# A change to a kernel

A Trainium2 kernel in raw Bass. Each change is traced through the code before it is run; then its result is given, and at the end why.

## The inputs

From the reference program:

~~~python
kernel_name = 'mk_adj_resnorm_d4_adj_64_3a7f29'
~~~

The reference program's inputs, by name, type and shape:

~~~text
x: float32 [3327, 64]
adj: float32 [3327, 3327]
L0_gnn_W: float32 [2, 128, 64]
L1_gnn_t: float32 [1]
L2_gnn_weight: float32 [64, 64]
L2_gnn_bias: float32 [64]
L3_gnn_W: float32 [64, 64]
L3_gnn_Theta: float32 [64, 64]
L3_gnn_Wq: float32 [64, 64]
L3_gnn_bq: float32 [64]
L3_gnn_Wv: float32 [64, 64]
L3_gnn_bv: float32 [64]
~~~

## The kernel

This version passes the check below. Parts that the changes do not touch are left out, as marked.

~~~python
from contextlib import ExitStack
import concourse.bass as bass
import numpy as np
from concourse import mybir
F32 = mybir.dt.float32
BF16 = mybir.dt.bfloat16
I16 = mybir.dt.int16
I8 = mybir.dt.int8
F8 = mybir.dt.float8e4
ALU = mybir.AluOpType
ACT = mybir.ActivationFunctionType
X = mybir.AxisListType.X
RMAX = bass.bass_isa.ReduceOp.max
RADD = bass.bass_isa.ReduceOp.add
N = 3327
D = 64
P = 128
NB = (N + P - 1) // P
NP = NB * P
# ... lines 20 to 23 left out
BANK = 512
# ... lines 25 to 30 left out
MID = HB // 2
LO, HI = slice(0, D), slice(D, P)
# ... lines 33 to 41 left out
for _it in range(2):
    PASSES += [(f"{s}{_it}", NB) for s in ("edge", "att", "cos", "down", "up")]
BASE = {}
_n = 0
for _name, _count in PASSES:
    BASE[_name] = _n
    _n += _count
EARLY = BASE["edge0"]
# ... lines 50 to 62 left out
def place(row):
    return 2 * (row % HB) + row // HB
def part_of_row(name, k):
    row = NB - 1 - k if name.startswith("decay") else EARLY_ORDER[name][k]
    return [row % HB in range(HB)[c] for c in CHUNKS].index(True)
def last_early_use(slot):
    order, _ = EARLY_PLACES["ode"]
    return BASE["ode"] + max(k for k in range(NB) if order[k % EARLY_RING] == slot)
EARLY_PLACES = early_places()
LATE_SLOTS = 8
HALF_HOMES = (7, 4)
HALF_RING = 2 * len(HALF_HOMES)
KEPT_BLOCKS = RING
CHUNKS = [slice(0, 4), slice(4, 8), slice(8, HB)]
PARTS = [slice(2 * c.start, 2 * c.stop) for c in CHUNKS]
CHUNK_COLS = [slice(c.start * P, c.stop * P) for c in CHUNKS]
EDGE_ORDER = [h * HB + b for c in CHUNKS for h in range(2) for b in range(HB)[c]]
EARLY_ORDER = {"hop0": EDGE_ORDER, "hop1": EDGE_ORDER[::-1], "ode": EDGE_ORDER}
PART_ORDER = {"hop0": (2, 1, 0), "hop1": (0, 1, 2), "ode": (2, 1, 0)}
EARLY_AT = {0: 7, 1: 6, 2: 4}
EARLY_LNS = 6
EDGE_CHUNK = [[EDGE_ORDER[k] % HB in range(HB)[c] for c in CHUNKS].index(True) for k in range(NB)]
KEPT_ROWS = [HB - 2, NB - 2, HB - 1, NB - 1]
OTHER_ROWS = [r for r in range(NB) if r not in KEPT_ROWS]
ROW_ORDER = {"edge": EDGE_ORDER, "att": list(range(NB)), "cos": OTHER_ROWS + KEPT_ROWS, "down": KEPT_ROWS + OTHER_ROWS,
# ... lines 88 to 93 stand in the diff
    last.update({4: EARLY - 1, 5: EARLY - 1, 6: last_early_use(5), 7: last_early_use(6)})
    count, places, resident = {s: 0 for s in range(LATE_SLOTS)}, {}, {}
    for name, _ in PASSES:
        if BASE[name] < EARLY:
            continue
        kind = name[:-1]
        for k, row in enumerate(ROW_ORDER[kind]):
            if kind == "down" and row in resident:
                slot, free = resident[row], None
            else:
                slot = min(HOMES[kind], key=lambda s: last[s])
                free = last[slot] + 1
                count[slot] += 1
            last[slot] = BASE[name] + k
            places[name, k] = slot, count[slot], free
            if kind == "cos" and row in KEPT_ROWS:
                resident[row] = slot
    return places
LATE_PLACES = late_places()
def piece_place(name, k, c):
    if name.startswith("att"):
        return (4 * k + c) % 3, 3
    return ((0, 2), (1, 2), (2, 5), (0, 3))[c] if k % 2 == 0 else ((1, 3), (2, 3), (0, 3), (1, 3))[c]
def thresholds(it):
    base = THETA0 + (1.0 - np.exp(-LAM * it)) * (THETA_MAX - THETA0)
    return float(base), float(min(base, 0.8)), float(min(base, 0.7))
def build_program(nc, adj, adj_t, x_nodes, early_weights, late_weights, rows, bq, consts, decay_consts, x_kept, out):
    ctx = ExitStack()
    with ctx:
        def sb(name, cols, dt):
            return ctx.enter_context(nc.sbuf_tensor(name, [P, cols], dt))
        def sem(name):
            return ctx.enter_context(nc.semaphore(name))
        slots = [sb(f"slot{i}", NP, F32) for i in range(RING)]
        arena = sb("arena", NB * NP // 4, F32)
# ... lines 129 to 131 left out
        pairs = sb("pairs", 2 * NP, F32)
        prod = [pairs[:, i * NP:(i + 1) * NP] for i in range(2)]
        agg_f = pairs[:, 0:HALF]
        col_rows = pairs[:, HALF:HALF + 2 * SUM_COLS]
        xw = sb("xw", NB * D, F32)
        cur = sb("cur", NB * D, F32)
        hats = sb("hats", NP + HALF, F32)
# ... lines 139 to 150 left out
        att_prod = prod + [work(NP)]
# ... lines 152 to 154 left out
        decay_rows = pairs[:, HALF + NP:HALF + NP + 2 * P]
        half_slots = [early_slots[s][:, i * HALF:(i + 1) * HALF] for s in HALF_HOMES for i in range(2)]
        support3 = query.bitcast(BF16)[:, 0:NB * 3 * D]
        nbr = [pairs[:, HALF + i * QUART:HALF + (i + 1) * QUART].bitcast(BF16) for i in range(4)]
        decay = [pairs[:, HALF + (4 + i) * QUART:HALF + (5 + i) * QUART] for i in range(2)]
        tri = decay_b[:, 0:P]
        rest_tri = decay_b[:, P:2 * P]
        start_bits = decay_b[:, 2 * P:3 * P]
        late_slots = slots + [hat_left, pairs[:, HALF + 2 * BANK:HALF + 2 * BANK + NP], early_slots[5], early_slots[6]]
        turned = [hat_right.bitcast(I16), agg_f.bitcast(I16)]
        wt = sb("wt", len(LATE_WEIGHTS) * P, F32)
        early_wt = hats[:, 0:len(EARLY_WEIGHTS) * P]
        W = {n: t[:, i * P:(i + 1) * P] for names, t in ((EARLY_WEIGHTS, early_wt), (LATE_WEIGHTS, wt))
             for i, n in enumerate(names)}
        rowt = sb("rowt", D + 2, F32)
        value_bias, query_bias, decay_bias = rowt[:, 0:D], rowt[:, D:D + 1], rowt[:, D + 1:D + 2]
        cst = sb("cst", 2 * P + 2 * NB, F32)
        ident, twice = cst[:, 0:P], cst[:, P:2 * P]
        real, not_real = cst[:, 2 * P:2 * P + NB], cst[:, 2 * P + NB:2 * P + 2 * NB]
        ident_b = sb("ident_b", P, BF16)
        comp_b = sb("comp_b", NB, BF16)
        zeros_b = sb("zeros_b", P, BF16)
        ones_b = sb("ones_b", BANK, BF16)
# ... lines 178 to 186 stand in the diff
        rowsum = sb("rowsum", 3, F32)
        cut = sb("cut", 2, F32)
        eps_t = sb("eps_t", 1, F32)
        ps = ctx.enter_context(nc.psum_tensor("ps", [P, 8 * BANK], F32))
        def bank(b, cols=BANK, at=0):
            return ps[:, b * BANK + at:b * BANK + at + cols]
        def node_psum(first):
            return blocks3(ps[:, first * BANK:first * BANK + NB * D])
        def per_node(t):
            return t.unsqueeze(2).to_broadcast([P, NB, D])
        def per_feature(t):
            return t.unsqueeze(1).to_broadcast([P, NB, D])
        def pieces3(t, c):
            return t[:, 0:NP].rearrange("p (h n) -> p h n", h=2)[:, :, c * PIECE:(c + 1) * PIECE]
        def pieces_psum(buf):
            return ps[:, 2 * buf * BANK:2 * (buf + 1) * BANK].rearrange("p (h n) -> p h n", h=2)[:, :, 0:PIECE]
        def turned_sums(t):
            at = 4 * BANK + t * P if t < MID else 6 * BANK + (t - MID) * P if t < 2 * MID else 4 * BANK + MID * P
            return ps[:, at:at + P]
        def halves(t):
            return t.rearrange("p (h n) -> p h n", h=2)
        def interleaved(t):
            return t.rearrange("p (n h) -> p h n", h=2)
        def chunk_of(c):
            return slice(8 * c, min(8 * c + 8, NB))
# ... lines 212 to 215 left out
        def early_psum(c):
            at = EARLY_AT[c] * BANK
            return ps[:, at:at + (CHUNKS[c].stop - CHUNKS[c].start) * P]
# ... lines 219 to 255 left out
        part_folded = sem("part_folded")
        part_centred = sem("part_centred")
        part_squared = sem("part_squared")
        part_var = sem("part_var")
        part_sd = sem("part_sd")
        part_ready = sem("part_ready")
        part_turned = sem("part_turned")
        part_xt = sem("part_xt")
        part_value = sem("part_value")
        struct_sq = sem("struct_sq")
        struct_done = sem("struct_done")
        query_f32 = sem("query_f32")
        shift_ready = sem("shift_ready")
        hat_ready = sem("hat_ready")
        hat_psum = sem("hat_psum")
        hat_copied = sem("hat_copied")
        comp_ready = sem("comp_ready")
        mask_psum = sem("mask_psum")
        right_ready = sem("right_ready")
        query_half = sem("query_half")
        piece_ready = sem("piece_ready")
        piece_read = sem("piece_read")
        negmax_ready = sem("negmax_ready")
        exp_done = sem("exp_done")
# ... lines 280 to 285 stand in the diff
        colsum_t = sem("colsum_t")
        part_max = sem("part_max")
        all_max = sem("all_max")
        part_sum = sem("part_sum")
        all_sum = sem("all_sum")
        soft_bias = sem("soft_bias")
        norm_sq = sem("norm_sq")
        norm_rt = sem("norm_rt")
        deg_sq = sem("deg_sq")
        deg_rt = sem("deg_rt")
        down_ready = sem("down_ready")
        up_ready = sem("up_ready")
        value_ready = sem("value_ready")
        down_evac = sem("down_evac")
        agg_psum = sem("agg_psum")
        edeg_read = sem("edeg_read")
        turned_psum = sem("turned_psum")
        turned_sbuf = sem("turned_sbuf")
        up_pruned = sem("up_pruned")
        out_ready = sem("out_ready")
        stored = sem("stored")
        block = ctx.enter_context(nc.Block())
        def place_of(name, k):
            if name.startswith("decay"):
                n = BASE[name] - BASE["decay0"] + k
                return half_slots[n % HALF_RING], half_loaded[n % HALF_RING], n // HALF_RING + 1
            if BASE[name] < EARLY:
# ... lines 313 to 315 left out
            slot, loads, _ = LATE_PLACES[name, k]
            return late_slots[slot], slot_loaded[slot], loads
        def landed(eng, name, k):
            slot, loaded, loads = place_of(name, k)
            eng.wait_ge(loaded, loads * 16)
            return slot
        def slot_of(name, k):
            return place_of(name, k)[0]
        def products_of(name):
            return att_prod if name.startswith("att") else prod
        @block.sync
        def _(sp):
            sp.dma_start(xw[:, :], x_nodes).then_inc(x_loaded, 16)
            def early_constants():
                sp.dma_start(cst[:, :], consts).then_inc(const_loaded, 16)
                sp.dma_start(early_wt, early_weights).then_inc(const_loaded, 16)
            def late_constants():
                sp.dma_start(wt[:, :], late_weights).then_inc(late_loaded, 16)
                sp.dma_start(rowt[:, 0:D], rows).then_inc(late_loaded, 16)
                sp.dma_start(rowt[:, D:D + 2], bq).then_inc(late_loaded, 16)
                sp.dma_start(decay_rows, decay_consts).then_inc(late_loaded, 16)
            def early_stream(name):
                for k in range(EARLY_RING if name in RESIDENT else 0, NB):
                    row = EARLY_ORDER[name][k]
                    if name == "hop0" and k == 2:
                        early_constants()
                    sp.wait_ge(block_done, BASE[name] + k + 1)
                    slot, loaded, _ = place_of(name, k)
                    sp.dma_start(slot[:, :], adj_t[row * P:(row + 1) * P, :]).then_inc(loaded, 16)
            def decay_stream(q, ks):
                for k in ks:
                    n = q * NB + k
                    free = last_early_use(HALF_HOMES[n // 2]) if n < HALF_RING else BASE["decay0"] + n - HALF_RING
                    sp.wait_ge(block_done, EARLY_RING + free + 1)
                    dst, loaded, _ = place_of(f"decay{q}", k)
                    src = halves(adj_t[(NB - 1 - k) * P:(NB - k) * P, :])[:, :, q * QUART:(q + 1) * QUART]
                    sp.dma_start(halves(dst), src).then_inc(loaded, 16)
            def late_stream(name, source, first=0, last=NB):
                kind, it = name[:-1], int(name[-1])
                for k, row in enumerate(ROW_ORDER[kind]):
                    home, _, free = LATE_PLACES[name, k]
# ... lines 357 to 362 stand in the diff
                        sp.wait_ge(decay_used, 4 + 2 * NB)
                    if kind == "down" and home == 4 and k < 6:
                        sp.wait_ge(piece_read, (2 * it + 2) * NB * 4 + 5)
                    if kind == "down" and home == 5 and k < 6:
                        sp.wait_ge(pruned, it * PRUNES + NB)
                        sp.wait_ge(product_free, (2 * it + 2) * NB + 2)
                    slot, loaded, _ = place_of(name, k)
                    sp.dma_start(slot[:, :], source[row * P:(row + 1) * P, :]).then_inc(loaded, 16)
            early_stream("hop0")
            late_constants()
            early_stream("hop1")
            early_stream("ode")
            decay_stream(0, range(NB))
            ahead = 6
            for j in range(ahead):
                decay_stream(1, range(NB)[4 * j:4 * j + 4])
                late_stream("edge0", adj, first=j, last=j + 1)
            decay_stream(1, range(4 * ahead, NB))
            for it in range(2):
                late_stream(f"edge{it}", adj, first=0 if it else ahead)
                if it == 0:
                    sp.wait_ge(part_ready, 3)
                    sp.dma_start(x_kept, cur[:, :]).then_inc(kept, 16)
                    sp.wait_ge(kept, 16)
                    sp.sem_inc(kept_read, 1)
                late_stream(f"att{it}", adj)
                late_stream(f"cos{it}", adj)
                late_stream(f"down{it}", adj)
                if it == 1:
                    sp.wait_ge(down_ready, 4)
                    sp.dma_start(xw[:, :], x_kept).then_inc(kept, 16)
                late_stream(f"up{it}", adj_t)
            for c in range(3):
                sp.wait_ge(out_ready, c + 1)
                sp.dma_start(out[:, PARTS[c], :], of_part(cur[:, :], c))\
                    .then_inc(stored, 16)
            sp.wait_ge(stored, 3 * 16)
        @block.gpsimd
        def _(pool):
            pool.memset(zeros_b[:, :], 0.0).then_inc(consts_made, 1)
            pool.memset(ones_b[:, :], 1.0).then_inc(consts_made, 1)
# ... lines 404 to 409 stand in the diff
                pool.wait_ge(part_sum, r + 1)
# ... lines 411 to 416 stand in the diff
            pe.sem_inc(block_done, EARLY_RING)
            pe.sem_inc(piece_read, 5)
            pe.sem_inc(product_free, 2)
            pe.sem_inc(decay_used, 4)
            def mm(o, l, r, start=True, stop=True):
                return pe.matmul(o, l, r, start=start, stop=stop, skip_group_check=True)
            def aggregate(name, k, source):
                slot = landed(pe, name, k)
                at = place(EARLY_ORDER[name][k]) * D
                last_block = k == NB - 1
                for c in PART_ORDER[name]:
                    for o, w in HALF_CHUNKS[c:c + 1 + c // 2]:
                        for h in range(2):
                            last = mm(ps[h * D:(h + 1) * D, o:o + w], source[:, at:at + D],
                                      slot[:, h * HALF + o:h * HALF + o + w], start=k == 0)
                    if last_block and c != PART_ORDER[name][2]:
                        last.then_inc(agg_part, 1)
                last.then_inc(block_done, 1)
            def gather(name, k, source, slot):
                row = ROW_ORDER[name[:-1]][k]
                for o, w in HALF_CHUNKS:
                    for h in range(2):
                        last = mm(ps[h * D:(h + 1) * D, o:o + w], source[:, place(row) * D:(place(row) + 1) * D],
                                  slot[:, h * HALF + o:h * HALF + o + w], start=k == 0)
# ... lines 441 to 532 left out
            for q in range(2):
# ... lines 534 to 540 left out
                def own_bits(k, c, q=q, marks=marks):
                    if c == 0:
                        pe.wait_ge(block_done, BASE[f"decay{q}"] + k + 1 + EARLY_RING)
# ... lines 544 to 547 left out
                def step(k, last_block=False, q=q, marks=marks, own_bits=own_bits):
                    dw = decay[k % 2].bitcast(BF16)
                    for c, (o, w) in enumerate(QUART_CHUNKS):
# ... lines 551 to 557 left out
                        at = place(NB - 1 - k) * 3 * D
                        for third in range(3):
                            for s in range(2):
                                last = mm(ps[s * D:(s + 1) * D, (4 + 2 * q + c) * BANK:(4 + 2 * q + c) * BANK + w],
                                          support3[:, at + third * D:at + (third + 1) * D],
# ... lines 563 to 578 left out
                    if q == 1 and k == 3:
                        fold_part(0, None, agg_cols[0], 1)
                    elif q == 1 and k == 10:
                        turn_part(0, 0, cur)
                    elif q == 1 and k == 12:
                        value_part(0, 0)
            def product(name, left, right):
                g = PRODUCTS.index(name)
                it, sums = g // 2, name.startswith("att")
                for b in (6, 7):
                    mm(bank(b), zeros_b[:, :], ones_b[:, :])
                def piece(k, c):
                    buf, ago = piece_place(name, k, c)
                    row = ROW_ORDER[name[:-1]][k]
                    if not sums and k == 0:
                        pe.wait_ge(right_ready, 2 * it + (1 if c == 0 else 2))
                    pe.wait_ge(piece_read, (g * NB + k) * 4 + c + 1 - ago + 5)
                    for h, side in enumerate((LO, HI)):
                        last = mm(bank(2 * buf + h, PIECE), left[side, row * P:(row + 1) * P],
                                  right[side, c * PIECE:(c + 1) * PIECE])
                    last.then_inc(piece_ready, 1)
                def columns(k):
                    if sums:
                        pe.wait_ge(rz_ready, it * NB + k + 1)
# ... lines 603 to 608 stand in the diff
                        m = s.shape[1]
                        last = mm(ps[32 * r:32 * r + m, (6 + h) * BANK:(6 + h) * BANK + w], s, moving[:, o:o + w],
                                  start=False)
                    last.then_inc(product_free if sums else block_done, 1)
                for k in range(2):
                    for c in range(4):
                        piece(k, c)
                if sums:
                    for k in range(2, NB):
                        piece(k, 0)
                        piece(k, 1)
                        piece(k, 2)
                        columns(k - 2)
                        piece(k, 3)
                else:
                    for c in range(3):
                        piece(2, c)
                    for k in range(2, NB):
                        piece(k, 3)
                        if k + 1 < NB:
                            piece(k + 1, 0)
                            piece(k + 1, 1)
                        columns(k - 2)
# ... lines 632 to 645 left out
            for it in range(2):
# ... lines 647 to 699 left out
                product(f"cos{it}", hat_left, hat_right)
# ... lines 701 to 710 left out
                for k in range(NB):
# ... lines 712 to 717 left out
                    gather(f"down{it}", k, cur, slot_of(f"down{it}", k))
# ... lines 719 to 726 left out
                def up_gather(k, it=it):
# ... lines 728 to 730 left out
                    gather(f"up{it}", k, cur, slot_of(f"up{it}", k))
# ... lines 732 to 742 left out
        def _(act):
            def early_evac(n, name, rank):
                if rank < 2:
                    act.wait_ge(agg_part, 2 * n + rank + 1)
                else:
                    act.wait_ge(block_done, EARLY_RING + BASE[name] + NB)
                c = PART_ORDER[name][rank]
                act.activation(agg_f[:, CHUNK_COLS[c]], ps[:, CHUNK_COLS[c]], ACT.Copy).then_inc(early_cols[c], 1)
            def features(r, first=0):
                act.wait_ge(xt_psum, r + 1)
                act.activation(xt[:, 0:2 * BANK], bank(first, 2 * BANK), ACT.Copy).then_inc(xt_act, 1)
# ... lines 754 to 756 left out
            def evac_part(c, source, n_done):
                act.wait_ge(block_done, EARLY_RING + n_done)
                act.activation(agg_f[:, CHUNK_COLS[c]], source[:, CHUNK_COLS[c]], ACT.Copy).then_inc(agg_cols[c], 1)
# ... lines 760 to 762 left out
            def root_part(n, c):
                act.wait_ge(part_var, n + 1)
                act.activation(part_small(small["var"][:, :], c), part_small(small["mean"][:, :], c), ACT.Sqrt,
                               bias=eps_t[:, 0:1], scale=1.0 / D).then_inc(part_sd, 1)
            def xt_part(it, c):
                act.wait_ge(part_turned, 3 * it + c + 1)
                cols = CHUNK_COLS[c]
                act.activation(xt[:, cols], ps[:, 4 * BANK + cols.start:4 * BANK + cols.stop], ACT.Copy)\
# ... lines 771 to 774 left out
            def early_xt(c):
                act.wait_ge(xt_psum, 2 + 3 - c)
                act.activation(xt[:, CHUNK_COLS[c]], early_psum(c), ACT.Copy).then_inc(xt_act, 1)
# ... lines 778 to 832 left out
            for it in range(2):
# ... lines 834 to 842 left out
                root(small["structural"][:, :], small["imp"][:, :], struct_sq, it + 1, struct_done)
                root(small["norm"][:, :], small["rnorm"][:, :], norm_sq, it + 1, norm_rt)
                act.wait_ge(hat_psum, 3 * it + 1)
                act.activation(hat_right, bank(4, HALF), ACT.Copy).then_inc(hat_copied, 1)
                for n in range(2):
                    act.wait_ge(hat_psum, 3 * it + n + 2)
                    for h in range(2):
                        act.activation(hat_left[:, h * HALF + n * QUART:h * HALF + (n + 1) * QUART],
                                       bank(4 + 2 * h, QUART), ACT.Copy).then_inc(hat_copied, 1)
                act.wait_ge(block_done, EARLY_RING + BASE[f"att{it}"])
                act.activation(edge_right[:, 0:2 * BANK], ps[:, 0:2 * BANK], ACT.Copy).then_inc(evac_act, 1)
                def exps(name, k):
                    bufs = products_of(name)
                    act.wait_ge(negmax_ready, PRODUCTS.index(name) * NB + k + 1)
                    b = k % len(bufs)
                    act.activation(bufs[b][:, 0:N], bufs[b][:, 0:N], ACT.Exp, bias=negmax[:, b:b + 1],
                                   accum_out=rowsum[:, b:b + 1]).then_inc(exp_done, 1)
                for k in range(NB):
                    exps(f"att{it}", k)
                def node_exp(r):
                    act.wait_ge(soft_bias, r + 1)
                    act.activation(small["node_e"][:, :], small["node_z"][:, :], ACT.Exp, bias=tiny["ngmax"][:, :],
                                   accum_out=tiny["psum_"][:, :]).then_inc(part_sum, 1)
                act.wait_ge(colsum_psum, 2 * it + 1)
                act.activation(col_rows[:, 0:SUM_COLS], bank(6, SUM_COLS), ACT.Copy).then_inc(colsum_sbuf, 1)
                node_exp(2 * it)
                def exp_and_sign(k):
                    exps(f"cos{it}", k)
                    act.wait_ge(row_cut, it * NB + k + 1)
                    row = ROW_ORDER["cos"][k]
# ... lines 873 to 880 stand in the diff
                act.activation(halves(col_rows), halves(ps[:, 6 * BANK:8 * BANK])[:, :, 0:SUM_COLS], ACT.Copy).then_inc(colsum_sbuf, 1)
                def copy_turned(pair):
                    for g, cols in enumerate((slice(0, 16 * P), slice(16 * P, NP))):
                        act.wait_ge(turned_psum, it * NB + 2 * pair + g + 1)
                        if pair == 1:
                            act.wait_ge(agg_psum, 4 * it + 4)
                        elif pair:
                            act.wait_ge(up_pruned, it * NB + 2 * (pair - 1))
                        act.activation(turned[pair % 2][:, cols],
                                       ps[:, 4 * BANK:4 * BANK + HALF].bitcast(I16)[:, cols], ACT.Copy)\
                            .then_inc(turned_sbuf, 1)
                copy_turned(0)
                act.wait_ge(block_done, EARLY_RING + BASE[f"up{it}"])
                for c, (o, w) in enumerate(HALF_CHUNKS):
                    act.activation(agg_f[:, o:o + w], ps[:, o:o + w], ACT.Copy).then_inc(down_evac, 1)
                for pair in range(1, HB):
                    copy_turned(pair)
                evac_part(0, ps, BASE[f"up{it}"] + NB)
                evac_part(2, ps, BASE[f"up{it}"] + NB)
                if it == 1:
                    for c in range(3):
                        square_part(EARLY_LNS + 3 + c, c)
                        root_part(EARLY_LNS + 3 + c, c)
        @block.vector
        def _(dve):
            links = [0]
            def link(ins):
                links[0] += 1
                ins.then_inc(dve_chain, 1)
                dve.wait_ge(dve_chain, links[0])
# ... lines 911 to 917 left out
            def centre_part(c):
                mean = small["mean"][:, :]
                link(dve.tensor_reduce(part_small(mean, c), of_part(scr_a, c), axis=X, op=ALU.add))
                link(dve.tensor_scalar(part_small(mean, c), part_small(mean, c), 1.0 / D, None, ALU.mult))
                dve.tensor_tensor(of_part(scr_a, c), of_part(scr_a, c), part_spread(mean, c), ALU.subtract)\
                    .then_inc(part_centred, 1)
            def var_part(n, c):
                dve.wait_ge(part_squared, n + 1)
                dve.tensor_reduce(part_small(small["mean"][:, :], c), of_part(scr_b, c), axis=X, op=ALU.add)\
                    .then_inc(part_var, 1)
            def scale_part(n, c):
                sd = small["var"][:, :]
                dve.wait_ge(part_sd, n + 1)
                link(dve.reciprocal(part_small(sd, c), part_small(sd, c)))
                return dve.tensor_tensor(of_part(cur[:, :], c), of_part(scr_a, c), part_spread(sd, c), ALU.mult)
            def decayed_part(c):
                dve.wait_ge(part_folded, c + 1)
                link(dve.tensor_tensor(of_part(scr_a, c), part_psum(c), of_part(cur[:, :], c), ALU.add))
                centre_part(c)
            def new_x_part(c):
# ... lines 938 to 941 left out
                dve.tensor_scalar(cur[:, (NB - 1) * D:NB * D], cur[:, (NB - 1) * D:NB * D], real[:, NB - 1:NB], None,
                                  ALU.mult).then_inc(part_ready, 1)
            def value_part(it, c):
                dve.wait_ge(part_value, 3 * it + c + 1)
                bias = per_feature(value_bias)[:, PARTS[c]]
                dve.tensor_tensor(of_part(scr_a, c), part_psum(c), bias, ALU.add).then_inc(value_ready, 1)
            def relu_part(n, c, dst):
                dve.wait_ge(part_folded, n + 1)
                return dve.scalar_tensor_tensor(out=of_part(dst, c), in0=part_psum(c), scalar=0.0,
                                                in1=part_spread(small["dv"][:, :], c), op0=ALU.max, op1=ALU.mult)
            def add_part(c):
                dve.wait_ge(tanh_done, c + 1)
                link(dve.tensor_tensor(of_part(scr_a, c), of_part(scr_a, c), of_part(xw[:, :], c), ALU.add))
            def drift_part(c):
                dve.wait_ge(folded, 6 + 3 - c)
                mean = part_small(small["mean"][:, :], c)
                link(dve.tensor_tensor(of_part(scr_b, c), blocks3(early_psum(c)), of_part(cur[:, :], c), ALU.mult))
                link(dve.tensor_reduce(mean, of_part(scr_b, c), axis=X, op=ALU.add))
                link(dve.tensor_scalar(mean, mean, 0.01, None, ALU.mult))
                link(dve.tensor_tensor(of_part(scr_a, c), of_part(scr_a, c), part_spread(small["mean"][:, :], c),
                                       ALU.subtract))
            def split_part(c):
# ... lines 964 to 966 left out
                link(dve.tensor_scalar(part, blocks3(early_psum(c)), float(1 << DECAY_SHIFT), None, ALU.mult))
# ... lines 968 to 996 left out
            link(dve.tensor_scalar(scr_a, cur[:, :], -0.1, 1.0, ALU.mult, ALU.add))
            link(dve.tensor_tensor(scr_a, scr_a, cur[:, :], ALU.add))
# ... lines 999 to 1005 left out
            def mask_of(k, q):
                slot = landed(dve, f"decay{q}", k)
                dve.wait_ge(decay_used, q * NB + k + 1)
                dve.tensor_scalar(nbr[(2 * q + k) % 4], slot, 0.0, None, ALU.not_equal).then_inc(block_done, 1)
# ... lines 1010 to 1035 left out
                        ready_part(5, 0)
                    elif q == 0 and k == 7:
                        split_part(0)
                    elif q == 1 and k == 4:
                        decayed_part(0)
                    elif q == 1 and k == 6:
                        var_part(EARLY_LNS + 0, 0)
                    elif q == 1 and k == 8:
                        new_x_part(0)
                    elif q == 1 and k == 14:
                        value_part(0, 0)
            dve.wait_ge(decay_used, 4 + 2 * NB)
            dve.tensor_scalar(agg_f[:, QUART:HALF], bank(6, QUART), decay_bias, None, ALU.add).then_inc(agg_cols[1], 1)
            decayed_part(1)
            decayed_part(2)
            var_part(EARLY_LNS + 1, 1)
            var_part(EARLY_LNS + 2, 2)
            new_x_part(1)
            new_x_part(2)
            def product_piece(name, k, c):
                g, bufs = PRODUCTS.index(name), products_of(name)
                if c == 0:
                    landed(dve, name, k)
                    if name.startswith("cos"):
# ... lines 1060 to 1065 stand in the diff
                dve.tensor_tensor_reduce(out=pieces3(bufs[k % len(bufs)], c),
                                         in0=pieces_psum(piece_place(name, k, c)[0]),
                                         in1=pieces3(slot_of(name, k), c), scale=1.0, scalar=-3.0e38, op0=ALU.mult,
                                         op1=ALU.max, accum_out=max4[:, 4 * (k % 2) + c:4 * (k % 2) + c + 1])\
                    .then_inc(piece_read, 1)
            def product_max(name, k):
                g = PRODUCTS.index(name)
                dve.wait_ge(piece_read, (g * NB + k) * 4 + 4 + 5)
                b = k % len(products_of(name))
                dve.tensor_reduce(negmax[:, b:b + 1], max4[:, 4 * (k % 2):4 * (k % 2) + 4], axis=X, op=ALU.max,
                                  negate=True).then_inc(negmax_ready, 1)
                if name.startswith("att"):
                    dve.memset(gates[:, k % 2:k % 2 + 1], 0.0).then_inc(block_done, 1)
            def attention_pass(name, weigh):
                for k in range(NB):
                    for c in range(4):
                        product_piece(name, k, c)
                    product_max(name, k)
                    if k:
                        weigh(k - 1)
                weigh(NB - 1)
            def cosine_pass(name, cut_of, prune):
                for k in range(NB):
                    for c in range(4):
# ... lines 1090 to 1097 left out
            def column_sums(g, dst):
                dve.wait_ge(colsum_t, g + 1)
                for part in range(2):
                    v = ps[:, (4 + 2 * part) * BANK:(4 + 2 * part) * BANK + MID * P]
                    v = v.rearrange("p (b h r z) -> p b h r z", h=2, r=2, z=32)[:, :, :, part, 0]
                    at = 2 * part * (MID + 1)
                    dve.tensor_copy(dst[:, at:at + 2 * MID].rearrange("p (b h) -> p b h", h=2), v)
                    rows = slice(part * D, part * D + D)
# ... lines 1106 to 1108 left out
            def node_softmax(r, meanwhile=None):
                dve.tensor_reduce(tiny["pmax"][:, :], small["node_z"][:, :], axis=X, op=ALU.max).then_inc(part_max, 1)
                dve.wait_ge(all_max, r + 1)
                dve.tensor_scalar(tiny["ngmax"][:, :], tiny["gmax"][:, :], -1.0, None, ALU.mult).then_inc(soft_bias, 1)
# ... lines 1113 to 1115 left out
            def above(dst, threshold):
                return dve.tensor_scalar(dst, small["node_e"][:, :], 1.0 / threshold, tiny["gsum"][:, :], ALU.mult,
                                         ALU.is_ge)
            for it in range(2):
                th_comp, th_edge, th_node = thresholds(it)
                S = {n: t[:, :] for n, t in small.items()}
                dve.tensor_scalar(tiny["query_shift"][:, :], query_bias, D ** -0.5, None, ALU.mult).then_inc(shift_ready, 1)
# ... lines 1123 to 1127 left out
                link(dve.tensor_tensor(scr_b, xw[:, :], xw[:, :], ALU.mult))
                link(dve.tensor_reduce(S["imp"], blocks3(scr_b), axis=X, op=ALU.add))
                dve.tensor_scalar(S["imp"], S["imp"], 1e-16, None, ALU.max).then_inc(struct_sq, 1)
                link(dve.tensor_tensor(scr_b, cur[:, :], cur[:, :], ALU.mult))
                link(dve.tensor_reduce(S["rnorm"], blocks3(scr_b), axis=X, op=ALU.add))
                dve.tensor_scalar(S["rnorm"], S["rnorm"], 1e-16, None, ALU.max).then_inc(norm_sq, 1)
                dve.wait_ge(norm_rt, it + 1)
                link(dve.tensor_scalar(S["rnorm"], S["norm"], 1e-8, None, ALU.max))
                link(dve.reciprocal(S["rnorm"], S["rnorm"]))
                dve.tensor_tensor(blocks3(scr_b), blocks3(cur[:, :]), per_node(S["rnorm"]), ALU.mult)\
                    .then_inc(hat_ready, 1)
                dve.wait_ge(struct_done, it + 1)
                link(dve.scalar_tensor_tensor(out=S["imp"], in0=S["structural"], scalar=0.5, in1=real, op0=ALU.mult,
                                              op1=ALU.mult))
                link(dve.tensor_tensor(S["imp"], S["imp"], not_real, ALU.add))
                dve.wait_ge(block_done, EARLY_RING + BASE[f"att{it}"])
                dve.tensor_copy(edge_right[:, 2 * BANK:HALF], ps[:, 2 * BANK:HALF]).then_inc(evac_dve, 1)
                def weigh(k):
                    dve.wait_ge(exp_done, 2 * it * NB + k + 1)
                    weight = dve.reciprocal(row_rz[:, k % 3:k % 3 + 1], rowsum[:, k % 3:k % 3 + 1])
                    if k == NB - 1:
                        link(weight)
                        weight = dve.tensor_tensor(row_rz[:, k % 3:k % 3 + 1], row_rz[:, k % 3:k % 3 + 1],
                                                   real[:, k:k + 1], ALU.mult)
# ... lines 1152 to 1155 left out
                link(column_sums(2 * it, S["colsum"]))
                link(dve.scalar_tensor_tensor(out=S["node_z"], in0=S["colsum"], scalar=0.5 / N, in1=S["imp"],
                                              op0=ALU.mult, op1=ALU.add))
                node_softmax(2 * it)
                above(comp_b[:, :], th_comp).then_inc(comp_ready, 1)
                link(above(S["comp"], th_comp))
                dve.tensor_scalar(S["blocked"], S["comp"], -HUGE, HUGE, ALU.mult, ALU.add).then_inc(comp_ready, 1)
                for n, cols in enumerate((slice(0, BANK), slice(BANK, HALF))):
                    dve.wait_ge(mask_psum, 2 * it + n + 1)
                    masked = dve.tensor_tensor(hat_right[:, cols], ps[:, 2 * BANK + cols.start:2 * BANK + cols.stop],
                                               hat_right[:, cols], ALU.mult)
                    if n == 0:
                        masked.then_inc(right_ready, 1)
                link(masked)
                dve.tensor_copy(hat_right[HI, HALF - 1:HALF], hat_right[HI, HALF - 2:HALF - 1]).then_inc(right_ready, 1)
                if it == 0:
                    dve.wait_ge(kept_read, 1)
                def cut_of(k):
                    dve.wait_ge(exp_done, (2 * it + 1) * NB + k + 1)
                    one = slice(k % 2, k % 2 + 1)
                    at = place(ROW_ORDER["cos"][k])
                    dve.scalar_tensor_tensor(out=cut[:, one], in0=rowsum[:, one], scalar=th_edge,
                                             in1=S["blocked"][:, at:at + 1], op0=ALU.mult, op1=ALU.add)\
                        .then_inc(row_cut, 1)
                def prune(k):
# ... lines 1181 to 1191 stand in the diff
                    dve.tensor_scalar(S["edeg"], S["conn"], 1e-6, None, ALU.max).then_inc(deg_sq, 1)
                    link(dve.scalar_tensor_tensor(out=S["colsum"], in0=S["conn"], scalar=0.0, in1=S["comp"],
                                                  op0=ALU.is_gt, op1=ALU.mult))
                node_softmax(2 * it + 1, degrees)
                link(above(S["imp"], th_node))
                link(dve.tensor_tensor(S["imp"], S["imp"], S["colsum"], ALU.mult))
                dve.wait_ge(deg_rt, it + 1)
                link(dve.reciprocal(S["dv"], S["dv"]))
                link(dve.tensor_tensor(S["imp"], S["imp"], S["dv"], ALU.mult))
                for b in (slice(NB - KEPT_BLOCKS, NB), slice(0, NB - KEPT_BLOCKS)):
                    dve.tensor_tensor(blocks3(cur[:, :])[:, b], blocks3(xw[:, :])[:, b], per_node(S["imp"])[:, b], ALU.mult)\
                        .then_inc(down_ready, 1)
                def down(k):
                    slot = halves(landed(dve, f"down{it}", k)[:, :])
                    row = ROW_ORDER["down"][k]
                    dve.scalar_tensor_tensor(out=slot, in0=interleaved(signs[:, row * NP:(row + 1) * NP]), scalar=0.0,
                                             in1=slot, op0=ALU.is_le, op1=ALU.mult).then_inc(pruned, 1)
                for k in range(KEPT_BLOCKS, NB):
                    down(k)
                    if k == KEPT_BLOCKS + 1:
                        column_sums(2 * it + 1, S["edeg"]).then_inc(edeg_read, 1)
                        dve.wait_ge(edeg_read, it + 1)
                        link(dve.tensor_scalar(S["edeg"], S["edeg"], 1e-6, None, ALU.max))
                        link(dve.reciprocal(S["edeg"], S["edeg"]))
                def up(k):
                    slot = landed(dve, f"up{it}", k)[:, :]
                    dve.wait_ge(turned_sbuf, it * NB + k // 2 * 2 + 2)
                    dve.scalar_tensor_tensor(out=slot, in0=interleaved(turned[k // 2 % 2].bitcast(I8))[:, k % 2],
                                             scalar=0.0, in1=slot, op0=ALU.is_le, op1=ALU.mult).then_inc(up_pruned, 1)
                def normalise(c):
                    dve.wait_ge(agg_psum, 4 * it + c + 1)
                    dve.tensor_tensor(blocks3(cur[:, :])[:, chunk_of(c)], node_psum(4)[:, chunk_of(c)],
                                      per_node(S["edeg"])[:, chunk_of(c)], ALU.mult).then_inc(up_ready, 1)
# ... lines 1225 to 1231 left out
                dve.wait_ge(block_done, EARLY_RING + BASE[f"up{it}"] + NB)
# ... lines 1233 to 1237 left out
            def kept_part(c):
                link(relu_part(6 + c, c, scr_a))
                link(dve.tensor_tensor(of_part(scr_a, c), of_part(scr_a, c), of_part(xw[:, :], c), ALU.add))
# ... lines 1241 to 1252 left out
def kernel(x, adj, L0_gnn_W, L1_gnn_t, L2_gnn_weight, L2_gnn_bias, L3_gnn_W, L3_gnn_Theta, L3_gnn_Wq, L3_gnn_bq,
# ... lines 1254 to 1262 left out
    xp[:N] = x
    ap = np.zeros((NP, NP), np.float32)
    ap[:N, :N] = adj
    ap_t = np.ascontiguousarray(ap.T)
    ap[:N, N] = adj[:, N - 1]
# ... lines 1268 to 1281 left out
    real[N - (NB - 1) * P:, NB - 1] = 0
# ... lines 1283 to 1290 left out
    args = [nc.dram_tensor(n, a.shape, F32, kind="ExternalInput").ap() for n, a in arrays.items()]
    kept = nc.dram_tensor("x_kept", (P, NB * D), F32, kind="Internal").ap()
    out = nc.dram_tensor("out", (P, NB, D), F32, kind="ExternalOutput").ap()
# ... lines 1294 to 1297 left out
    return np.ascontiguousarray(got.reshape(NP, D)[:N])
~~~

## The check

Each version is built for the chip and then run in the instruction-level simulator with its race detector on. The run must end, and the outputs must be finite and agree with the reference within bounds. A version can fail by a data race, a semaphore race, a deadlock, NaN or inf, wrong values, a read of memory that it has not written, or a refusal by the build. The simulator fills memory that was never written with NaN and refuses most reads of bytes that still belong to an earlier tile.

## Change 1, to the kernel above

~~~diff
--- before.py
+++ after.py
@@ -88,6 +88,7 @@
              "up": [h * HB + b for b in range(HB) for h in range(2)]}
 HOMES = {"edge": (0, 1, 2, 3, 5, 6, 7), "att": (0, 1, 2, 3), "cos": (0, 1, 2, 3), "down": range(6),
          "up": range(6)}
+SHARE = 512
 PRUNES = NB + NB - KEPT_BLOCKS
 def late_places():
     last = {s: last_early_use(s) for s in range(RING)}
@@ -178,9 +179,11 @@
         ones32 = sb("ones32", 32, F32)
         small = {n: sb(n, NB, F32) for n in
                  ("mean", "var", "structural", "colsum", "imp", "comp", "blocked", "norm", "rnorm",
-                  "conn", "node_z", "node_e", "dv", "edeg")}
+                  "conn", "conn_share", "node_z", "node_e", "dv", "edeg")}
         tiny = {n: sb(n, 1, F32) for n in ("pmax", "gmax", "ngmax", "psum_", "gsum", "thr", "query_shift")}
         max4 = sb("max4", 2 * 4, F32)
+        share_marks = sb("share_marks", SHARE, BF16)
+        share_sink = sb("share_sink", SHARE, BF16)
         row_rz = sb("row_rz", 3, F32)
         gates = sb("gates", 2, F32)
         negmax = sb("negmax", 3, F32)
@@ -280,6 +283,9 @@
         rz_ready = sem("rz_ready")
         row_cut = sem("row_cut")
         pruned = sem("pruned")
+        share_marked = sem("share_marked")
+        share_pruned = sem("share_pruned")
+        share_summed = sem("share_summed")
         product_free = sem("product_free")
         colsum_psum = sem("colsum_psum")
         colsum_sbuf = sem("colsum_sbuf")
@@ -357,6 +363,9 @@
                     if free is None or not first <= k < last:
                         continue
                     sp.wait_ge(block_done, EARLY_RING + free)
+                    behind = free - 1 - BASE[f"cos{it}"]
+                    if kind in ("cos", "down") and 0 <= behind < NB:
+                        sp.wait_ge(share_summed, it * NB + behind + 1)
                     if name == "edge1" and home > 5 and k < 8:
                         sp.wait_ge(turned_psum, NB)
                     if name == "edge0" and home == 5:
@@ -404,6 +413,16 @@
             pool.memset(ones32[:, :], 1.0).then_inc(consts_made, 1)
             pool.memset(start_bits, -float(MARK - NEIGHBOURS * P) / P).then_inc(consts_made, 1)
             pool.memset(eps_t[:, :], LN_EPS).then_inc(consts_made, 1)
+            def prune_share(it, k):
+                slot = slot_of(f"cos{it}", k)
+                cols = slice(N - SHARE, N)
+                pool.wait_ge(row_cut, it * NB + k + 1)
+                if it * NB + k:
+                    pool.wait_ge(share_pruned, it * NB + k)
+                pool.tensor_scalar(share_marks[:, :], prod[k % 2][:, cols], cut[:, k % 2:k % 2 + 1], None, ALU.is_ge)\
+                    .then_inc(share_marked, 1)
+                pool.wait_ge(share_marked, it * NB + k + 1)
+                pool.tensor_tensor(slot[:, cols], slot[:, cols], share_marks[:, :], ALU.mult).then_inc(share_pruned, 1)
             def node_softmax(r):
                 pool.wait_ge(part_max, r + 1)
                 pool.partition_all_reduce(tiny["gmax"][:, :], tiny["pmax"][:, :], P, RMAX).then_inc(all_max, 1)
@@ -411,6 +430,8 @@
                 pool.partition_all_reduce(tiny["gsum"][:, :], tiny["psum_"][:, :], P, RADD).then_inc(all_sum, 1)
             for it in range(2):
                 node_softmax(2 * it)
+                for k in range(NB):
+                    prune_share(it, k)
                 node_softmax(2 * it + 1)
         @block.tensor
         def _(pe):
@@ -603,6 +624,7 @@
                         moving, s = att_prod[k % 3], row_rz[:, k % 3:k % 3 + 1]
                     else:
                         pe.wait_ge(pruned, it * PRUNES + k + 1)
+                        pe.wait_ge(share_pruned, it * NB + k + 1)
                         moving, s = slot_of(name, k), ones32[:, :]
                     for o, r, h in SUM_CHUNKS:
                         w = min(SUM_COLS, N - o)
@@ -873,8 +895,18 @@
                     act.activation(interleaved(sign_marks[:, row * NP:(row + 1) * NP]), halves(prod[k % 2][:, 0:NP]),
                                    ACT.Sign, bias=cut[:, k % 2:k % 2 + 1], scale=-1.0, saturate=False)                        .then_inc(product_free, 1)
                 act.wait_ge(right_ready, 2 * it + 2)
+                def sum_share(k):
+                    at = place(ROW_ORDER["cos"][k])
+                    act.wait_ge(share_pruned, it * NB + k + 1)
+                    if it * NB + k:
+                        act.wait_ge(share_summed, it * NB + k)
+                    act.activation(share_sink[:, :], slot_of(f"cos{it}", k)[:, N - SHARE:N], ACT.Copy,
+                                   accum_out=small["conn_share"][:, at:at + 1]).then_inc(share_summed, 1)
                 for k in range(NB):
                     exp_and_sign(k)
+                    if k:
+                        sum_share(k - 1)
+                sum_share(NB - 1)
                 node_exp(2 * it + 1)
                 root(small["dv"][:, :], small["edeg"][:, :], deg_sq, it + 1, deg_rt)
                 act.wait_ge(colsum_psum, 2 * it + 2)
@@ -1060,6 +1092,7 @@
                         dve.wait_ge(product_free, g * NB + k + 1)
                         if k >= 2:
                             dve.wait_ge(pruned, g // 2 * PRUNES + k - 1)
+                            dve.wait_ge(share_marked, g // 2 * NB + k - 1)
                     elif k >= 3:
                         dve.wait_ge(product_free, g * NB + k - 2 + 2)
                 dve.wait_ge(piece_ready, (g * NB + k) * 4 + c + 1)
@@ -1181,11 +1214,14 @@
                     slot = slot_of(f"cos{it}", k)
                     at = place(ROW_ORDER["cos"][k])
                     dve.wait_ge(row_cut, it * NB + k + 1)
-                    dve.scalar_tensor_tensor(out=slot[:, 0:N], in0=prod[k % 2][:, 0:N],
-                                             scalar=cut[:, k % 2:k % 2 + 1], in1=slot[:, 0:N], op0=ALU.is_ge,
+                    cols = slice(0, N - SHARE)
+                    dve.scalar_tensor_tensor(out=slot[:, cols], in0=prod[k % 2][:, cols],
+                                             scalar=cut[:, k % 2:k % 2 + 1], in1=slot[:, cols], op0=ALU.is_ge,
                                              op1=ALU.mult, accum_out=S["conn"][:, at:at + 1]).then_inc(pruned, 1)
                 cosine_pass(f"cos{it}", cut_of, prune)
                 dve.wait_ge(pruned, it * PRUNES + NB)
+                dve.wait_ge(share_summed, it * NB + NB)
+                link(dve.tensor_tensor(S["conn"], S["conn"], S["conn_share"], ALU.add))
                 link(dve.tensor_tensor(S["imp"], S["conn"], S["norm"], ALU.mult))
                 link(dve.tensor_tensor(S["node_z"], S["imp"], not_real, ALU.add))
                 def degrees():
~~~

### Trace

1. The hunks, in order.
 - `SHARE = 512`.
 - New SBUF tensors: `conn_share` (104 bytes a partition), `share_marks` and `share_sink` (1024 bytes each).
 - Three semaphores: `share_marked`, `share_pruned`, `share_summed`.
 - SP `late_stream`: an extra wait on `share_summed` when the slot's last use was in the same iteration's cos pass.
 - GpSimd: `prune_share` reads `prod[k % 2]` and `cut`, and rewrites columns 2815 to 3326 of the cos slot. It runs between the two node softmaxes.
 - PE `columns`: a wait on `share_pruned`.
 - ScalarE: `sum_share` into `conn_share`.
 - VectorE: `product_piece` waits on `share_marked`; `prune` narrows to columns 0 to 2814; the conn sum is added.

2. Space and operands. Growth is about 2.1 KiB a partition and three semaphores; the totals cannot be formed from the printed lines. The GpSimd operands are `prod`, `cut`, a slot and `share_marks`, all SBUF, so the Trainium skill's PSUM page, which bars GpSimd from PSUM, is respected. `share_marks` holds 0 or 1, exact in bf16. The widths agree at 512. Nothing here fails.

3. Does GpSimd read finished data? `prune_share(0, 0)` waits `row_cut` at 1. `cut_of(0)` increments it after `dve.wait_ge(exp_done, ...)`, so the exp of block 0 has completed, and the slot had landed before VectorE's products. For block 13 the wait is 14, for block 25 it is 26, and iteration 1 starts at 27. Each block increments `row_cut` once. `share_marks` is written before `pool.wait_ge(share_marked, it * NB + k + 1)` and rewritten only after `share_pruned` of the preceding block. The GpSimd-to-GpSimd dependencies therefore carry semaphore waits.

4. Do VectorE and GpSimd touch the same slot bytes? VectorE writes 0 to 2814, GpSimd 2815 to 3326; these are disjoint. The earlier readers of the GpSimd columns are VectorE's products of that block, which precede its exp and so its `row_cut`. PE's `columns(k)` waits both `pruned` and `share_pruned` at k + 1. ScalarE's `sum_share(k)` waits `share_pruned` at k + 1. This is closed.

5. Can `prod` or `cut` be overwritten early inside the pass? Product block 2 waits `share_marked` at 1, which is block 0; block 25 waits at 24, meaning blocks 0 to 23 are marked, and its buffer `prod[1]` was last used by block 23. `cut_of(2)` comes from VectorE with the exp of block 2, which itself needs those products. Hence `cut` is protected too. Blocks 24 and 25 have no later product block, so their protection has to come from elsewhere.

6. Do the slot reloads wait? Cos uses four slots. Cos k = 4 reloads the slot of k = 0, `behind` is 0, and SP waits `share_summed` at 1. Cos k = 25 has `behind` = 21 and waits at 22. `share_summed` of block 21 follows its `share_pruned`. PE's read is covered by `block_done`. The cos slots are safe.

7. Is the engine order free of a cycle? ScalarE runs `exp_and_sign(k)` and then `sum_share(k - 1)`, which needs GpSimd block k - 1, which needs only `row_cut` of k - 1. VectorE's block k + 2 needs the mark of k. PE's `columns(k)` needs the share of k. Each chain descends to lower blocks, so no cycle appears. `conn_share` has all 26 columns written, since `place(row)` covers every row once, before VectorE's wait at it * 26 + 26.

8. Who else writes the memory of `prod`? `pairs` is shared. HB is 13 with 26 blocks, so HALF is 13 * 128 = 1664 and BANK is 512. `late_slots[5]` is `pairs[:, HALF + 2 * BANK:HALF + 2 * BANK + NP]`, columns 2688 to 6015. `prod[0]` is columns 0 to 3327, so GpSimd's read of `prod[0]` for an even block covers `pairs` 2815 to 3326, wholly inside slot 5. `prod[1]`'s share begins at 3328 + 2815 = 6143, outside it. The last even block is 24.

9. When is slot 5 loaded in the down pass? `HOMES["down"]` is `range(6)`. Down k = 0 to 3 are `KEPT_ROWS`, resident in slots 0 to 3, with `free` None, so no DMA and no wait. At k = 4 the least-recent slot is 4; at k = 5 in iteration 0 it is slot 5, last used in edge0. Its `free - 1` lies before `BASE["cos0"]`, so `behind` is negative and the new `share_summed` wait is skipped. What remains is the `block_done` wait for that earlier use, `sp.wait_ge(pruned, it * PRUNES + NB)` and `sp.wait_ge(product_free, (2 * it + 2) * NB + 2)`, plus the `piece_read` wait of k = 4.

10. Do those waits imply that GpSimd's mark of block 24 is done? `pruned` at 26 means VectorE finished `prune(25)`; VectorE's latest wait on the share before it is `share_marked` at 24, which covers block 23. `product_free` at 54 means ScalarE's Sign of block 25 is done; before it on that queue stands `sum_share(23)`, which waits `share_pruned` at 24, again block 23. `sum_share(24)` comes after the Sign of 25. PE's pieces of block 25 precede `columns(23)`. SP's own latest share wait is 22, from cos k = 25. `piece_read` is VectorE's alone. No path leads from GpSimd block 24's `tensor_scalar` to this DMA.

11. Could VectorE's new `dve.wait_ge(share_summed, it * NB + NB)` close it? It stands after `cosine_pass`, while `pruned` reaches 26 with the last prune, before that wait. SP may issue the slot 5 load while VectorE is still waiting. The DMA writes columns 2688 to 6015 of `pairs` while GpSimd may still read 2815 to 3326. The old protection counted every reader of `prod`; the new reader is absent from it.

12. Another writer of `pairs` after the pass: ScalarE's `col_rows` copy stands after `sum_share(25)` on its queue, whose wait covers GpSimd. That one is ordered.

13. Forecast: one fault found, an unordered GpSimd read of `prod[0]` for block 24 against the down pass's DMA into slot 5. GpSimd will usually finish in time, so values may well come out right, but nothing orders the pair and the race detector should report it. No certain deadlock, NaN or build refusal was found ahead of it.

Verdict before the run: it fails with a data race (chance of passing: 8 in 100).

### Result

The version failed with a data race.

~~~text
RaceCondition: Single-core race (core 0)
WRITE(pairs) without proper synchronization with prior op READ(pairs) which is Pool instruction #62, but this WRITE is only synchronized with Pool instructions through #61. The current op is SDMA packets on HWDGE queue of SP (qSPDynamicHW) engines 0,1,2,3,4,5,6,7,8,9,10,11,12,13,14,15 (#197 on engine 0).
Prior Instruction I-984 :  PL TensorScalarPtr wait:S[share_pruned]>=24 out=[dt.bfloat16@share_marks_set:[[512, 128], [1, 512]]] in=[dt.float32@pairs_set+2815:[[6656, 128], [1, 512]], dt.float32@cut_set:[[2, 128], [1, 1]]] op0=AluOpType.is_ge reverse0=False op1=AluOpType.bypass reverse1=False apply_transpose=False is_tensor_scalar_addr=False is_scalar_tensor_tensor=False is_tensor_tensor_scan=False negate_second_output=False  update:S[share_marked]++1
Current Instruction I-470 :  SP DMACopy wait:S[product_free]>=54 out=[dt.float32@pairs_set+2688:[[6656, 128], [1, 3328]]] in=[dt.float32@adj_set+425984:[[3328, 128], [1, 3328]]] queue=qSPDynamicHW mode=Copy oob_is_err=True cce_op=AluOpType.bypass single_packet=False ant_dge_precooked=True  update:S[slot_loaded5]+=16
~~~

## Trying a fix

Steps 8 to 11 found this fault. The Pool read waiting `share_pruned` at 24 is `prune_share(0, 24)`; the SP write at `pairs` 2688, waiting `product_free` at 54, is down's slot 5 load. That load needs a wait on `share_marked`, whose increment ends the read.

~~~diff
--- before.py
+++ after.py
@@ -375,4 +375,5 @@
                     if kind == "down" and home == 5 and k < 6:
                         sp.wait_ge(pruned, it * PRUNES + NB)
+                        sp.wait_ge(share_marked, (it + 1) * NB)
                         sp.wait_ge(product_free, (2 * it + 2) * NB + 2)
                     slot, loaded, _ = place_of(name, k)
~~~

Counts 26 and 52 cover every mark of the iteration, block 24 included. GpSimd needs only cos work whose loads SP has already issued, so no cycle arises, and later marks follow the counted ones on GpSimd. The VectorE and ScalarE writers of `pairs` wait on the share already. The remaining risks are a hidden fault later in the run and a threshold flipped by the connection sum, now added in two parts; both look small. Chance of passing: 88 in 100.

The patched version passed the check.

The run confirms that the wait closes the reported pair and that no other fault shows; the patched version was not run on a chip. The patch cures the fault and keeps the whole split. It asks for one block more than the race needs: block 25's mark reads `pairs` from 6143, outside slot 5, so some overlap of that mark with the load is given up. The printed lines show no other overwrite of the bytes that GpSimd marks from that lacks an order after its read.

## Why change 1 failed

Every read of a buffer's bytes by another engine must be ordered before those bytes are overwritten. That rule comes from the message and from the overview page of the Trainium skill, which calls unsynced concurrent access to the same memory a real hazard. Before the change, `pruned` and `product_free` protected these lines, since VectorE and ScalarE were the last readers of `prod`. A chip could be harmed too (not run): a late GpSimd would compare `adj` values with the cut.

The trace in hindsight. Steps 8 to 11 decided it: the aliased columns, the skipped wait, and the count showing GpSimd covered only through block 23. HB and HALF in step 8 rest on left-out lines; the message's offset bears HALF out. Step 10's order of PE's last pieces also leans on left-out lines, and the message's Pool count supports its conclusion. Step 10 also calls `piece_read` VectorE's alone, but `pe.sem_inc(piece_read, 5)` gives it five opening counts from PE; that changes nothing, since they say nothing of GpSimd's mark. The passing run of the patched version settles the doubts on space and cycles for the check. The trace named no second fault, and the run showed none.

To carry over. When a change gives another engine a share of reading a buffer, find every tensor that aliases those bytes and check that each later overwrite is ordered, by its own wait or through a chain of waits, after the new reader's last read of those bytes, not only after the old readers'.
